# A change to a kernel

A Trainium2 kernel in raw Bass. Each change is traced through the code before it is run; then its result is given, and at the end why.

## The inputs

From the reference program:

~~~python
kernel_name = 'mk_macaron_d1_jaxref_r8_f149ac'
_drawn_inputs = setup_inputs
def setup_inputs(seed: int=0):
    np.random.seed(seed)
    _w = jnp.asarray
    def _L0_attn_setup():
        import jax, jax.numpy as jnp
        import numpy as np
        H = 512
        D = H // 4
        key = jax.random.key(seed)
        k1, k2, k3, k4, k5 = jax.random.split(key, 5)
        x = jax.random.normal(k1, (4, 512, H), dtype=jnp.float32)
        s_in = 1.0 / np.sqrt(H)
        Wqkv = jax.random.normal(k2, (H, 3 * D), dtype=jnp.float32) * s_in
        bqkv = jax.random.normal(k3, (3 * D,), dtype=jnp.float32) * 0.01
        Wo = jax.random.normal(k4, (D, H), dtype=jnp.float32) * (1.0 / np.sqrt(D))
        bo = jax.random.normal(k5, (H,), dtype=jnp.float32) * 0.01
        return {'x': x, 'Wqkv': Wqkv, 'bqkv': bqkv, 'Wo': Wo, 'bo': bo}
    _L0_attn_in = _L0_attn_setup()
    def _L0_ffn_setup():
        import jax, jax.numpy as jnp
        import numpy as np
        TOP_K = 2
        key = jax.random.key(seed)
        k0, k1, k2 = jax.random.split(key, 3)
        B, S, D, H, E = (4, 256, 512, 512, 8)
        sc = 1.0 / np.sqrt(D).astype(np.float32)
        x = jax.random.normal(k0, (B, S, D), dtype=jnp.float32)
        W_gate = jax.random.normal(k1, (D, E), dtype=jnp.float32) * sc
        b_gate = jnp.zeros((E,), dtype=jnp.float32)
        W_e = jax.random.normal(k2, (E, D, H), dtype=jnp.float32) * sc
        b_e = jnp.zeros((E, H), dtype=jnp.float32)
        return {'x': x, 'W_gate': W_gate, 'b_gate': b_gate, 'W_e': W_e, 'b_e': b_e}
    _L0_ffn_in = _L0_ffn_setup()
    _d = {'L0_attn_x': _L0_attn_in['x'], 'L0_attn_Wqkv': _L0_attn_in['Wqkv'], 'L0_attn_bqkv': _L0_attn_in['bqkv'], 'L0_attn_Wo': _L0_attn_in['Wo'], 'L0_attn_bo': _L0_attn_in['bo'], 'L0_ffn_W_gate': _L0_ffn_in['W_gate'], 'L0_ffn_b_gate': _L0_ffn_in['b_gate'], 'L0_ffn_W_e': _L0_ffn_in['W_e'], 'L0_ffn_b_e': _L0_ffn_in['b_e']}
    _x0 = _d['L0_attn_x']
    _d['L0_attn_x'] = jax.random.normal(jax.random.fold_in(jax.random.key(seed), 1), (4, 256, 512), dtype=_x0.dtype)
    del _x0
    return _d
def setup_inputs(seed=0):
    import zlib
    import numpy as np
    out = dict(_drawn_inputs(seed))
    spreads = {'L0_ffn_b_gate': (0.0, 0.1), 'L0_ffn_b_e': (0.0, 0.1)}
    factors = {'L0_attn_bqkv': 2.964, 'L0_attn_bo': 4.171}
    for name, (base, spread) in spreads.items():
        noise = np.random.default_rng([zlib.crc32(name.encode()), seed]).standard_normal(out[name].shape)
        drawn = base * np.exp(spread * noise) if base else spread * noise
        out[name] = jnp.asarray(drawn.astype(out[name].dtype))
    for name, factor in factors.items():
        out[name] = (out[name] * factor).astype(out[name].dtype)
    return out
~~~

## The kernel

This version passes the check below. Parts that the changes do not touch are left out, as marked.

~~~python
from contextlib import ExitStack
import concourse.bass as bass
from concourse import mybir
P = 128
ALU = mybir.AluOpType
ACT = mybir.ActivationFunctionType
F32 = mybir.dt.float32
F32R = mybir.dt.float32r
BF16 = mybir.dt.bfloat16
I32 = mybir.dt.int32
U32 = mybir.dt.uint32
AX_X = mybir.AxisListType.X
EPS = 1e-5
TOP_K = 2
def macaron_kernel(nc, x_in, w_qkv, b_qkv, w_o, b_o, w_gate, b_gate, w_e, b_e, out):
    B, S, H = x_in.shape
    E, _, HO = w_e.shape
    D = w_o.shape[0]
    T = B * S
    NT = T // P
    NC = H // P
    TB = S // P
    J = NT * TOP_K
    JB = TB * TOP_K
    NS = T * TOP_K // P + E - 1
    WE = NC * H
# ... lines 27 to 34 stand in the diff
    Q = P // NC
    assert S == 2 * P and D == P and HO == H and H == 512 and NT <= 8 and NT % 2 == 0
    assert T & (T - 1) == 0 and 3 < NA <= 6 and NS < OUT
    x_rows = x_in.rearrange("b s h -> (b s) h")
    out_rows = out.rearrange("b s h -> (b s) h")
    with ExitStack() as ctx:
        def sb(name, shape, dt=F32, at=ctx):
            return at.enter_context(nc.sbuf_tensor(name, shape, dt))
        def psum(name, shape):
            return ctx.enter_context(nc.psum_tensor(name, shape, F32))
        def sem(name):
            return ctx.enter_context(nc.semaphore(name))
# ... lines 47 to 49 left out
        XG = 3
        YB = 3
        ZB = 2
# ... lines 53 to 62 left out
        wqkv = sb("wqkv", [P, NC, 3 * D])
# ... lines 64 to 81 left out
        before = sb("before", [P, P], BF16)
        ones = sb("ones", [P, P], BF16)
        iota_e = sb("iota_e", [P, E])
        iota_r = sb("iota_r", [P, P], BF16)
# ... lines 86 to 95 left out
        rank_f = sb("rank_f", [P, J])
        rank_u = sb("rank_u", [P, J], U32)
        slot_r = sb("slot_r", [P, J], U32)
        rank_t = sb("rank_t", [P, J], U32)
# ... lines 100 to 105 left out
        sent = sb("sent", [1, TOP_K * YB], I32)
# ... lines 107 to 124 left out
                row_hot = sb("row_hot", [P, J, P], BF16, at=part)
# ... lines 126 to 130 left out
                xt_att = sb("xt_att", [P, NC, S], at=part)
# ... lines 132 to 160 left out
        def ypre_at(f, s):
            return (ypre_late if f else ypre)[:, s, :]
        def yrow_at(f, s):
            if f == 0:
                return yrow[:, s, :]
            return yrow_late[:] if s == YB - 1 else xn[:, s, :]
        def z_slot(i):
            return z_rows[:, i % ZB, :, :]
# ... lines 169 to 173 left out
        qk_ps = psum("qk_ps", [P, 512])
        v_ps = psum("v_ps", [P, 512])
# ... lines 176 to 178 left out
        y_ps = [y0_ps, qk_ps]
        gate_ps = g_ps[:, 0:S]
        logit_ps = g_ps[:, S:S + TB * P].rearrange("p (t c q) -> p t c q", t=TB, c=NC)
        rank = rk_ps[:, 0:(NT + 1) * E].rearrange("p (t e) -> p t e", e=E)
# ... lines 183 to 197 left out
        dve_step = sem("dve_step")
# ... lines 199 to 201 left out
        xn_made = sem("xn_made")
        xn_stored = [sem(f"xn_stored{s}") for s in range(NT)]
        tp_full = sem("tp_full")
        tp_copied = sem("tp_copied")
# ... lines 206 to 210 left out
        rank_done = sem("rank_done")
        rank_read = sem("rank_read")
        in_tile_made = sem("in_tile_made")
        mark_made = sem("mark_made")
        row_made = sem("row_made")
        row_hot_made = sem("row_hot_made")
# ... lines 217 to 220 left out
        gathered = [sem(f"gathered{s}") for s in range(XG)]
        xt_made = sem("xt_made")
        exp_done = sem("exp_done")
        ypre_made = sem("ypre_made")
        yrow_made = sem("yrow_made")
        scattered = [sem(f"scattered{s}") for s in range(YB)]
        z_in = [sem(f"z_loaded{s}") for s in range(ZB)]
# ... lines 228 to 234 stand in the diff
        qk_copied = sem("qk_copied")
        v_done = sem("v_done")
# ... lines 237 to 245 left out
        x_att = sem("x_att")
        out_stored = sem("out_stored")
        def of(kind, b):
            return [(kind, i) for i in range(TB * b, TB * (b + 1))]
        tp_uses = [u for b in range(B) for u in of("g0", b)] + [("exp0", t) for t in range(NS)]
        tp_uses += of("att", 0)
        norms = [u for b in range(B) for u in of("g0", b)] + of("att", 0) + of("att", 1)
        for b in range(B):
# ... lines 254 to 260 stand in the diff
            return n if n < NT else n % XN
        def xn_at(n):
# ... lines 263 to 268 left out
        LISTS = [(0, NS, J, g_ps), (0, NA, JA, v_ps), (NA, NS - NA, J, g_ps)]
        def marks(n):
            _, tiles, cols, _ = LISTS[n]
# ... lines 272 to 278 stand in the diff
        LO_IN_TILE = [2, 2, 2, 2, 1, 2]
        LOAD_AHEAD = 10
# ... lines 281 to 283 left out
        def split_lo(eng, n, done):
            eng.wait_ge(hi_made, n + 1)
            eng.tensor_tensor(half(wlo, n), half(raw, n), half(whi, n).bitcast(F32),
                              ALU.subtract).then_inc(done, 1)
        HEADS, STEP = (E, NA), 6
        LOOPS = [(NS - 1 - h) // STEP for h in HEADS]
        REST = [h + n * STEP for h, n in zip(HEADS, LOOPS)]
        def slot_uses(ring, s):
            return sum(1 for t in range(NS) if t % ring == s)
        block = ctx.enter_context(nc.Block())
        @block.sync
        def _(sp):
# ... lines 296 to 326 left out
            def wait_scatters(f, k):
# ... lines 328 to 332 left out
                for s in range(YB):
                    sp.wait_ge(scattered[s], counts[s])
            def z_from(f, k):
                return z_dram[f].rearrange("(k t p) h -> k p t h", k=TOP_K, p=P)[k]
            for k in range(TOP_K):
                wait_scatters(0, k)
                for i in range(TB):
                    sp.dma_start(z_slot(i)[:, k, :], z_from(0, k)[:, i, :]).then_inc(z_first[i][k], 16)
            for i in range(TB, NT):
                sp.wait_ge(x_ffn, i - ZB + 1)
# ... lines 343 to 348 stand in the diff
            for i in range(NT):
                sp.wait_ge(x_ffn, NT + i + 1)
                sp.dma_start(out_rows[i * P:(i + 1) * P, :], x[:, i, :]).then_inc(out_stored, 16)
            for s in range(YB):
                sp.wait_ge(scattered[s], 16 * 2 * slot_uses(YB, s))
            sp.wait_ge(out_stored, 16 * NT)
        @block.gpsimd
        def _(pool):
            steps = [0]
            def link(ins):
                steps[0] += 1
                ins.then_inc(const_step, 1)
                pool.wait_ge(const_step, steps[0])
# ... lines 362 to 392 left out
            def deviations(kind, b):
                n = norm_no[(kind, TB * b)]
                s = n % MR
                pool.wait_ge(var_made, n // TB + 1)
                if n >= MR:
                    pool.wait_ge(xn_made, n - MR + TB)
                pool.tensor_tensor(rstd[:, s:s + TB], var_eps[:, s:s + TB], neg_half[:], ALU.pow
                                   ).then_inc(rstd_made, 1)
# ... lines 401 to 407 left out
            def scatter(f, t):
# ... lines 409 to 412 left out
                ).then_inc(scattered[t % YB], 16)
            def experts(f):
                def listed(n, upto):
                    pool.wait_ge(tok_made, n + 1)
                    for s in range(NT):
                        pool.wait_ge(xn_stored[s], 16 * stores_from(s, upto))
                if f:
# ... lines 420 to 425 stand in the diff
                        listed(2, len(norms))
# ... lines 427 to 463 stand in the diff
            act.wait_ge(gate_zeroed, 2)
            act.dma_start(wg[:, :, 0:E], w_gate.rearrange("(c p) e -> p c e", p=P)).then_inc(gate_in, 16)
# ... lines 466 to 470 left out
            def store_xn(i):
                m = norm_no[("g1", i)]
                act.wait_ge(xn_made, m + 1)
                act.dma_start(xn_dram[1][i * P:(i + 1) * P, :], xn_at(m)
                              ).then_inc(xn_stored[xn_slot(m)], 16)
            def normalise(i):
                act.wait_ge(off_made, i // TB + 1)
                act.activation(xn_at(i), x[:, i, :], ACT.Identity, bias=off[:, i:i + 1],
                               scale=rstd[:, i:i + 1]).then_inc(xn_made, 1)
# ... lines 480 to 490 left out
            def copy_logits(f, b):
                m = f * B + b
                act.wait_ge(gate_done, m + 1)
                if m:
                    act.wait_ge(logit_done, m)
                act.activation(logit_t[:], gate_ps, ACT.Identity, bias=bg[:]).then_inc(gate_copied, 1)
            def copy_att(b):
                for i in range(TB * b, TB * (b + 1)):
                    n = use_no[("att", i)]
                    if b:
                        act.wait_ge(v_done, b)
                    act.wait_ge(tp_full, n + 1)
                    act.activation(xt_att[:, :, (i % TB) * P:(i % TB + 1) * P],
                                   tp_ps[n % 2][:].rearrange("p (c t) -> p c t", c=NC),
                                   ACT.Copy).then_inc(tp_copied, 1)
            def mark_partition(n):
# ... lines 507 to 513 stand in the diff
                        act.wait_ge(exp_done, done)
# ... lines 515 to 541 stand in the diff
                        split_hi(hi_left.pop(0))
                with act.Fori(first, LOOPS[f]) as r:
# ... lines 544 to 550 stand in the diff
                act.wait_ge(qk_done, b + 1)
                if b:
                    act.wait_ge(score_done, b)
                for j in range(2):
                    act.activation(qk[:, j, :], qk_ps[:, j * S:(j + 1) * S], ACT.Identity,
                                   bias=bqk[:, j:j + 1]).then_inc(qk_copied, 1)
            def softmax(b):
# ... lines 558 to 561 left out
                for q in range(TB):
                    act.activation(prob[:, q, :], sp_ps[:, q * S:(q + 1) * S], ACT.Exp,
                                   bias=nmax[:, q:q + 1], scale=SCALE,
# ... lines 565 to 585 left out
            copy_att(0)
            copy_qk(0)
# ... lines 588 to 618 stand in the diff
            def warm_up(n, bank=rk_ps):
                for _ in range(n):
                    pe.matmul(bank[:], ones[:], ones[:].unsqueeze(1).broadcast_to([P, 4, P]),
                              start=True, stop=True)
            def transpose_xn(kind, b):
                for i in range(TB * b, TB * (b + 1)):
                    n, m = use_no[(kind, i)], norm_no[(kind, i)]
                    pe.wait_ge(xn_made, m + 1)
# ... lines 627 to 635 left out
            exp_uses = {n: int(kind[-1]) * NS + t for n, (kind, t) in enumerate(tp_uses) if kind[:3] == "exp"}
            def gate(f, b):
                pe.wait_ge(tp_copied, use_no[(f"g{f}", TB * (b + 1) - 1)] + 1)
                if f * B + b:
                    pe.wait_ge(logit_read, f * B + b)
                for c in range(NC):
                    last = pe.matmul(gate_ps[c * Q:(c + 1) * Q, :], wg[:, c, :], xt_gate[:, c, :],
                                     start=True, stop=True)
                last.then_inc(gate_done, 1)
            def transpose_logits(f, b):
                pe.wait_ge(gate_copied, f * B + b + 1)
                for i in range(TB):
                    last = pe.transpose(logit_ps[:, i, :, :].rearrange("p c q -> p (c q)"),
                                        logit_t[:, i * P:(i + 1) * P], ident[:])
                last.then_inc(logit_done, 1)
            def count(f, b):
                pe.wait_ge(onehot_made, f * B + b + 1)
                if b:
                    pe.wait_ge(rank_read, f * (B + 1) + b)
                elif f:
                    pe.wait_ge(rank_read, B + 1)
                if f and b == B - 1:
                    pe.wait_ge(rank_read, f * (B + 1) + b + 1)
                for i in range(TB * b, TB * (b + 1)):
                    for k in range(TOP_K):
# ... lines 661 to 663 left out
                        last = pe.matmul(rank[:, i + 1:NT + 1, :], ones[:], rest,
                                         start=False, stop=(i == NT - 1 and k == TOP_K - 1),
                                         skip_group_check=True)
                last.then_inc(rank_done, 1)
            def token_list(n):
                _, tiles, cols, bank = LISTS[n]
                pe.wait_ge(mark_made, 2 * (n + 1))
                for j in range(cols):
                    if j % JB == 0:
                        pe.wait_ge(row_hot_made, ((n > 0) * J + j) // JB + 1)
                    last = pe.matmul(list_at(tiles, bank), row_hot[:, j, :], marks(n)[1][:, :, j, :],
                                     start=(j == 0), stop=(j == cols - 1))
# ... lines 676 to 682 stand in the diff
                    for c in range(NC):
                        last = pe.transpose(tp_ps[(n0 + t) % 2][:, c * P:(c + 1) * P],
                                            xg_at(f, t % XG)[:, c * P:(c + 1) * P], ident[:])
                    last.then_inc(tp_full, 1)
                def product(t, tile_no, copied, made, read, between=None):
                    e = pe.value_load(eid[0:1, bass.ds(tile_no, 1)], min_val=0, max_val=E - 1)
                    pe.wait_ge(tp_copied, copied)
                    if read is not None:
                        pe.wait_ge(ypre_made, read)
                    if f == 0 and t < E:
# ... lines 693 to 699 stand in the diff
                    for rows, w in ((hi, whi), (hi, wlo), (lo, whi)):
                        if rows is lo:
                            if between is not None:
                                between()
                            pe.wait_ge(xt_made, made)
                        for c in range(NC):
                            last = pe.matmul(y_ps[t % 2][:], rows[:, c * P:(c + 1) * P],
                                             w[:, bass.ds(e * WE + c * H, H)],
                                             start=(n == 0), stop=(rows is lo and c == NC - 1))
                            n += 1
# ... lines 710 to 733 stand in the diff
                    tile(t)
                if f:
                    pe.wait_ge(eid_made, 3)
                with pe.Fori(0, LOOPS[f]) as r:
                    for j in range(STEP):
                        t = HEADS[f] + j
# ... lines 740 to 770 stand in the diff
                    pe.wait_ge(ot_copied, b)
                for q in range(TB):
                    last = pe.matmul(sp_ps[:, q * S:(q + 1) * S], qk[:, 0, q * P:(q + 1) * P],
                                     qk[:, 1, :], start=True, stop=True)
                last.then_inc(score_done, 1)
            def transpose_prob(b):
                pe.wait_ge(prob_made, TB * (b + 1))
                for k in range(TB):
                    for q in range(TB):
                        last = pe.transpose(sp_ps[:, k * S + q * P:k * S + (q + 1) * P],
                                            prob[:, q, k * P:(k + 1) * P], ident[:])
                last.then_inc(pt_done, 1)
            def mix_v(b):
                pe.wait_ge(pt_copied, b + 1)
                pe.wait_ge(v_made, b + 1)
                for k in range(TB):
# ... lines 787 to 798 stand in the diff
            warm_up(12)
            for b in range(B):
# ... lines 801 to 816 left out
            pe.wait_ge(z_first[0][0], 16)
            warm_up(WARM_ATT)
# ... lines 819 to 866 stand in the diff
            steps = [0]
            def step(ins):
                steps[0] += 1
                ins.then_inc(dve_step, 1)
                return steps[0]
            def link(ins):
                dve.wait_ge(dve_step, step(ins))
# ... lines 874 to 909 left out
            def choose(f, b):
# ... lines 911 to 916 left out
                for i in range(TB):
                    dve.wait_ge(dve_step, tops[i])
                    last = step(dve.max_index(topi[:, i, :], top[:, i, :], logit[:, i, :]))
                dve.wait_ge(dve_step, last)
                dve.tensor_tensor(onehot[:, TB * b:TB * (b + 1), :, :],
                                  iota_e[:].unsqueeze(1).unsqueeze(1).broadcast_to([P, TB, TOP_K, E]),
                                  topi[:, :, 0:TOP_K].unsqueeze(3).broadcast_to([P, TB, TOP_K, E]),
                                  ALU.is_equal).then_inc(onehot_made, 1)
                tiles = slice(TB * b, TB * (b + 1))
# ... lines 926 to 928 left out
                dve.wait_ge(dve_step, placed)
                step(dve.scalar_tensor_tensor(
# ... lines 931 to 969 stand in the diff
                link(dve.tensor_tensor(passed[:, 0:tiles], iota_t[0:1, 0:tiles].unsqueeze(2).broadcast_to([1, tiles, E]),
                                       ends.unsqueeze(1).broadcast_to([1, tiles, E]), ALU.is_ge))
                link(dve.tensor_reduce(eid_f[:, first:first + tiles], passed[:, 0:tiles], AX_X, ALU.add))
                dve.tensor_scalar(eid[:, first:first + tiles], eid_f[:, first:first + tiles], float(E - 1), None,
                                  ALU.min).then_inc(eid_made, 1)
# ... lines 975 to 1040 left out
            def tile_starts(f):
# ... lines 1042 to 1055 left out
                rank_row(B - 1).then_inc(row_made, 1)
                dve.wait_ge(dve_step, tile_step)
                tile_step = step(dve.tensor_tensor(excl[:], incl[:], ntile[:], ALU.subtract))
                step(rank_tile(B - 1))
                dve.wait_ge(dve_step, tile_step)
            def slots(f):
                link(dve.tensor_tensor(picked[:], onehot[:], excl[:].unsqueeze(1).unsqueeze(1)
                                       .broadcast_to([P, NT, TOP_K, E]), ALU.mult))
                link(dve.tensor_reduce(start_t[:], picked[:].rearrange("p t k e -> p (t k) e"), AX_X, ALU.add))
                link(dve.tensor_tensor(slot_t[:], start_t[:], rank_t[:], ALU.add))
# ... lines 1066 to 1072 stand in the diff
                                      xt_hi_at(f, t % 2).bitcast(F32), ALU.subtract).then_inc(xt_made, 1)
                def bias(t, tile_no, done, used):
                    e = dve.value_load(eid[0:1, bass.ds(tile_no, 1)], min_val=0, max_val=E - 1)
                    dve.wait_ge(exp_done, done)
                    if used is not None:
                        dve.wait_ge(yrow_made, used)
                    dve.tensor_tensor(ypre_at(f, t % 2), y_ps[t % 2][:],
# ... lines 1080 to 1104 stand in the diff
                    tile(t)
                    if f and t == NA - 1:
# ... lines 1107 to 1109 left out
                with dve.Fori(0, LOOPS[f]) as r:
                    for j in range(STEP):
                        t = HEADS[f] + j
                        lo_rows(t + 1, r * STEP + (n0 + t + 2))
                        bias(t, r * STEP + t, r * STEP + (f * NS + t + 1), r * STEP + (f * NS + t - 1))
# ... lines 1115 to 1129 stand in the diff
                if b >= 2:
                    dve.wait_ge(ot_done, b - 1)
                dve.tensor_tensor(v_ring[b % 2][:], v_ps[:, 0:TB * D].rearrange("p (t d) -> p t d", t=TB),
                                  bv_bc[:].unsqueeze(1).broadcast_to([P, TB, D]), ALU.add
                                  ).then_inc(v_made, 1)
# ... lines 1135 to 1168 left out
            for s in range(YB):
                dve.wait_ge(scattered[s], 16 * slot_uses(YB, s))
            add_bv(0)
            def score_max(b):
                dve.wait_ge(score_done, b + 1)
                if b:
# ... lines 1175 to 1184 stand in the diff
                    dve.scalar_tensor_tensor(out=x[:, i, :], in0=y_ps[q][:], scalar=pinv[:, q:q + 1],
                                             in1=x[:, i, :], op0=ALU.mult, op1=ALU.add).then_inc(x_att, 1)
            for b in range(B - 1):
                score_max(b)
                if b:
                    dve.wait_ge(x_att, TB * b)
                    moments("g1", b - 1)
                if b + 2 < B:
                    add_z_batch(b + 2)
                if b:
# ... lines 1195 to 1223 stand in the diff
            experts(1)
            for i in range(0, NT, 2):
# ... lines 1226 to 1228 left out
            for i in range(NT):
                dve.wait_ge(lower_added, i // 2 + 1)
                dve.wait_ge(z_half_in[1][i // 2], 16)
                dve.tensor_tensor(x[:, i, :], x[:, i, :], z_half(1, i, 1)[:, 0, :], ALU.add).then_inc(x_ffn, 1)
_INS = ['L0_attn_x', 'L0_attn_Wqkv', 'L0_attn_bqkv', 'L0_attn_Wo', 'L0_attn_bo',
        'L0_ffn_W_gate', 'L0_ffn_b_gate', 'L0_ffn_W_e', 'L0_ffn_b_e']
def kernel(**inputs):
# ... lines 1236 to 1241 left out
    for name in _INS:
        a = _np.ascontiguousarray(inputs[name])
        arrays[f"in_{name}_dram"] = a
        args.append(nc.dram_tensor(f"in_{name}_dram", a.shape, _mybir.dt.from_np(a.dtype),
# ... lines 1246 to 1251 left out
~~~

## The check

Each version is built for the chip and then run in the instruction-level simulator with its race detector on. The run must end, and the outputs must be finite and agree with the reference within bounds. A version can fail by a data race, a semaphore race, a deadlock, NaN or inf, wrong values, a read of memory that it has not written, or a refusal by the build. The simulator fills memory that was never written with NaN and refuses most reads of bytes that still belong to an earlier tile. The race detector takes semaphore waits and drains, with what follows from them, as order. Queue order serves between TensorE's matmuls and transposes, except in the row-tile case below; on another engine it does not order a compute instruction's write after an earlier compute instruction's read, whatever the distance. It also counts as data races, when nothing orders them, two engines on one PSUM bank and 32-partition quadrant, reads included; two matmuls from different row tiles of one tiling mode into one bank and quadrant; and two Pool instructions in which different Q7 cores both read or both write the same 16 partitions, the cores being counted from each operand's start partition. A wait on an engine's compute instruction covers its earlier compute instructions. Most reads of SBUF or PSUM bytes last written under another tensor's name are refused, padding included.

## Change 1, to the kernel above

~~~diff
--- before.py
+++ after.py
@@ -27,8 +27,7 @@
     SCALE = float(D) ** -0.5
     HALF_MEAN = 0.5 / TOP_K
     NO_PAIR = 2 * TOP_K * T
-    NB = 2
-    NY = NS - NB
+    NY = (NS - 1, NS - 2)
     JA = (NT - TB) * TOP_K
     NA = -(-(JA * P - E * (P - 1)) // P)
     OUT = 64
@@ -228,7 +227,6 @@
         z_half_in = [[sem(f"z_half_loaded{k}_{i}") for i in range(NT // 2)] for k in range(TOP_K)]
         lower_added = sem("lower_added")
         z_first = [[sem(f"z_first{i}_{k}") for k in range(TOP_K)] for i in range(TB)]
-        z_summed = sem("z_summed")
         x_ffn = sem("x_ffn")
         bo_added = sem("bo_added")
         qk_done = sem("qk_done")
@@ -254,7 +252,7 @@
             tp_uses += (of("att", b + 1) if b + 1 < B else []) + (of("g1", b - 1) if b else [])
             norms += (of("g1", b - 1) if b else []) + (of("att", b + 2) if b + 2 < B else [])
         norms += of("g1", B - 1)
-        tp_uses += of("g1", B - 1) + [("exp1", t) for t in range(NS)]
+        tp_uses += [("exp1", 0)] + of("g1", B - 1) + [("exp1", t) for t in range(1, NS)]
         use_no = {u: n for n, u in enumerate(tp_uses)}
         norm_no = {u: n for n, u in enumerate(norms)}
         def xn_slot(n):
@@ -272,7 +270,7 @@
             if n == 1:
                 return in_tile_a[:], mark_a[:]
             return in_tile[:, 0:cols, 0:tiles], mark[:, :, 0:cols, 0:tiles]
-        WARM = [16, 4, 0]
+        WARM = [16, 10, 0]
         WARM_ATT = 14
         HI_AHEAD = 10
         LO_AHEAD = 5
@@ -343,6 +341,9 @@
                 sp.dma_start(z_slot(i), z_dram[0].rearrange("(k t p) h -> t p k h", k=TOP_K, p=P)[i]
                              ).then_inc(z_in[i % ZB], 16)
             for k in range(TOP_K):
+                if k == 0:
+                    for s in range(XG):
+                        sp.wait_ge(gathered[s], 16 * 2 * slot_uses(XG, s))
                 wait_scatters(1, k)
                 for i in range(0, NT, 2):
                     sp.dma_start(z_half(k, i, 2), z_from(1, k)[:, i:i + 2, :]).then_inc(z_half_in[k][i // 2], 16)
@@ -420,6 +421,8 @@
                     pool.wait_ge(v_done, B)
                 listed(f, norm_no[("g1", NT - TB)] if f else NT)
                 for t in range(XG + 1):
+                    if f and t == 2:
+                        deviations("g1", B - 1)
                     gather(f, t)
                 for t in range(NS):
                     if f and t + XG + 1 == NA:
@@ -427,37 +430,25 @@
                     if t + XG + 1 < NS:
                         gather(f, t + XG + 1)
                     scatter(f, t)
-            def sum_z(i):
-                pool.wait_ge(z_in[i % ZB], 16 * (i // ZB))
-                z = z_slot(i)
-                pool.tensor_tensor(z[:, 0, :], z[:, 0, :], z[:, 1, :], ALU.add).then_inc(z_summed, 1)
             def add_bo(b):
+                pool.wait_ge(xn_made, norm_no[("att", min(TB * (b + 2), NT) - 1)] + 1)
                 for i in range(TB * b, TB * (b + 1)):
-                    pool.wait_ge(xn_made, norm_no[("att", i)] + 1)
                     pool.tensor_tensor(x[:, i, :], x[:, i, :], bo_bc[:], ALU.add).then_inc(bo_added, 1)
-            def attention_input(b):
-                for i in range(TB * b, TB * (b + 1)):
-                    sum_z(i)
-                deviations("att", b)
             for b in range(B):
                 deviations("g0", b)
             experts(0)
             pool.wait_ge(att_in, 16 * ATT_LOADS)
             deviations("att", 0)
-            pool.wait_ge(xn_made, norm_no[("att", TB - 1)] + 1)
-            attention_input(1)
+            deviations("att", 1)
             add_bo(0)
-            add_bo(1)
             for b in range(B):
-                if b + 2 < B:
-                    for i in range(TB * (b + 2), TB * (b + 3)):
-                        sum_z(i)
                 if b:
                     deviations("g1", b - 1)
                 if b + 2 < B:
                     deviations("att", b + 2)
-                    add_bo(b + 2)
-            deviations("g1", B - 1)
+                    add_bo(b + 1)
+                if b + 2 == B:
+                    add_bo(B - 1)
             experts(1)
         @block.scalar
         def _(act):
@@ -507,7 +498,7 @@
                 act.wait_ge(in_tile_made, n + 1)
                 act.activation(marks(n)[1][:, 0], marks(n)[0], ACT.Identity, scale=part_id[:]).then_inc(mark_made, 1)
             def experts(f):
-                n0 = use_no[(f"exp{f}", 0)]
+                n0 = use_no[(f"exp{f}", 1)] - 1
                 def hi_rows(t, full, done):
                     act.wait_ge(tp_full, full)
                     if done is not None:
@@ -515,27 +506,31 @@
                     act.activation(xt_hi_at(f, t % 2), tp_ps[(n0 + t) % 2][:], ACT.Copy
                                    ).then_inc(tp_copied, 1)
                 def relu(t, made, sent):
-                    if t < NY:
+                    if t < NY[f]:
                         act.wait_ge(ypre_made, made)
                     else:
                         act.wait_ge(exp_done, f * NS + t + 1)
                     if sent is not None:
                         act.wait_ge(scattered[t % YB], sent)
-                    act.activation(yrow_at(f, t % YB), ypre_at(f, t % 2) if t < NY else y_ps[t % 2][:], ACT.Relu,
+                    act.activation(yrow_at(f, t % YB), ypre_at(f, t % 2) if t < NY[f] else y_ps[t % 2][:], ACT.Relu,
                                    scale=HALF_MEAN).then_inc(yrow_made, 1)
                 def sent(t):
                     return 16 * (f * slot_uses(YB, t % YB) + t // YB)
                 def tile(t):
                     if t + 1 < NS:
                         hi_rows(t + 1, n0 + t + 2, f * NS + t or None)
-                    if f and t == 1:
+                    if f and t == 0:
+                        copy_logits(1, B - 1)
+                    if f and t == 2:
                         mark_partition(2)
-                    relu(t, f * NY + t + 1, sent(t) or None)
+                    relu(t, f * NY[0] + t + 1, sent(t) or None)
                 head, first = HEADS[f], 0 if f == 0 else 1
                 hi_left = list(range(HI_AHEAD, 2 * E)) if f == 0 else []
                 if f:
                     act.wait_ge(wo_done, TB * B)
-                hi_rows(0, n0 + 1, None)
+                hi_rows(0, use_no[(f"exp{f}", 0)] + 1, None)
+                if f:
+                    copy_gate(1, B - 1)
                 for t in range(head + first * STEP):
                     tile(t)
                     if hi_left:
@@ -544,7 +539,7 @@
                     for j in range(STEP):
                         t = head + j
                         hi_rows(t + 1, r * STEP + (n0 + t + 2), r * STEP + (f * NS + t))
-                        relu(t, r * STEP + (f * NY + t + 1), r * (16 * STEP // YB) + sent(t))
+                        relu(t, r * STEP + (f * NY[0] + t + 1), r * (16 * STEP // YB) + sent(t))
                 for t in range(REST[f], NS):
                     tile(t)
             def copy_qk(b):
@@ -588,31 +583,29 @@
             for b in range(B):
                 if b + 1 < B:
                     copy_att(b + 1)
-                else:
-                    copy_logits(1, b - 2)
-                    copy_qk(b)
-                    copy_gate(1, b - 1)
-                    copy_logits(1, b - 1)
                 if b == 0:
                     for s in range(YB):
                         act.wait_ge(scattered[s], 16 * slot_uses(YB, s))
+                if b == B - 1:
+                    copy_logits(1, b - 2)
                 softmax(b)
                 if b == B - 2:
                     copy_logits(1, b - 2)
-                if b + 2 < B:
+                if b + 1 < B:
                     copy_qk(b + 1)
                 act.wait_ge(pt_done, b + 1)
                 if b:
                     act.wait_ge(ot_done, b)
                 act.activation(pt[:].rearrange("p t s -> p (t s)"), sp_ps[:], ACT.Copy
                                ).then_inc(pt_copied, 1)
+                if b == B - 1:
+                    copy_gate(1, b - 1)
                 act.wait_ge(ot_done, b + 1)
                 act.activation(ot, sp_ps[:, 0:S], ACT.Copy).then_inc(ot_copied, 1)
                 if 0 < b < B - 1:
                     copy_gate(1, b - 1)
+            copy_logits(1, B - 2)
             mark_partition(1)
-            copy_gate(1, B - 1)
-            copy_logits(1, B - 1)
             experts(1)
         @block.tensor
         def _(pe):
@@ -676,7 +669,7 @@
                 last.then_inc(list_done, 1)
                 warm_up(WARM[n], sp_ps)
             def experts(f):
-                n0 = use_no[(f"exp{f}", 0)]
+                n0 = use_no[(f"exp{f}", 1)] - 1
                 def transposes(t, landed, free_sem, free):
                     pe.wait_ge(gathered[t % XG], landed)
                     pe.wait_ge(free_sem, free)
@@ -693,7 +686,7 @@
                         pe.wait_ge(hi_made, 2 * (t + 1))
                         pe.wait_ge(lo_made, 2 * (t + 1))
                     n = 0
-                    if t >= NY:
+                    if t >= NY[f]:
                         pe.matmul(y_ps[t % 2][:], ident[:], be_bc[:, bass.ds(e * H, H)], start=True, stop=False)
                         n = 1
                     hi, lo = xt_hi_at(f, t % 2), xt_lo_at(f, t % 2)
@@ -710,24 +703,36 @@
                     last.then_inc(exp_done, 1)
                 def landed(t):
                     return 16 * (f * slot_uses(XG, t % XG) + t // XG + 1)
+                def next_transposes(t):
+                    last = use_no[(f"exp{f}", t)] - 2
+                    if t >= 2 and last in exp_uses:
+                        transposes(t, landed(t), xt_made, exp_uses[last] + 1)
+                    else:
+                        transposes(t, landed(t), tp_copied, last + 1)
                 def inside(t):
-                    if t == 0:
-                        transposes(1, landed(1), tp_copied, n0)
-                        if f:
-                            count(1, B - 1)
-                    if f and t == 2:
+                    if f == 0 and t == 0:
+                        next_transposes(1)
+                    if f and t == 0:
+                        transpose_xn("g1", B - 1)
+                    if f and t == 1:
+                        transpose_logits(1, B - 1)
+                    if f and t == 3:
                         token_list(2)
                     if f and t == NA - 1:
-                        transposes(t + 1, landed(t + 1), xt_made, f * NS + t)
+                        next_transposes(t + 1)
                 def tile(t):
-                    if t and t + 1 < NS and not (f and t == NA - 1):
-                        transposes(t + 1, landed(t + 1), xt_made, f * NS + t)
-                    product(t, t, n0 + t + 1, f * NS + t + 1, f * NY + t - 1 if f or t >= 2 else None,
-                            lambda: inside(t))
-                transposes(0, landed(0), tp_copied, n0 - 1)
-                if f:
-                    transpose_logits(1, B - 1)
-                else:
+                    if t and t + 1 < NS and not (f and t in (1, NA - 1)):
+                        next_transposes(t + 1)
+                    product(t, t, use_no[(f"exp{f}", t)] + 1, f * NS + t + 1,
+                            f * NY[0] + t - 1 if f or t >= 2 else None, lambda: inside(t))
+                    if f and t == 0:
+                        next_transposes(1)
+                        gate(1, B - 1)
+                    if f and t == 1:
+                        count(1, B - 1)
+                        next_transposes(2)
+                next_transposes(0)
+                if f == 0:
                     warm_up(3)
                 pe.wait_ge(eid_made, f + 1)
                 for t in range(HEADS[f]):
@@ -740,31 +745,30 @@
                         transposes(t + 1, r * (16 * STEP // XG) + landed(t + 1), xt_made,
                                    r * STEP + (f * NS + t))
                         product(t, r * STEP + t, r * STEP + (n0 + t + 1), r * STEP + (f * NS + t + 1),
-                                r * STEP + (f * NY + t - 1))
+                                r * STEP + (f * NY[0] + t - 1))
                 for t in range(REST[f], NS):
                     tile(t)
-            def project_qk(b, j):
-                if j == 0:
-                    pe.wait_ge(tp_copied, use_no[("att", TB * (b + 1) - 1)] + 1)
-                    if b:
-                        pe.wait_ge(qk_copied, 2 * b)
-                    else:
-                        pe.wait_ge(yrow_made, NS)
-                    if b >= 2:
-                        pe.wait_ge(x_att, TB * (b if b == B - 1 else b - 1))
-                for c in range(NC):
-                    last = pe.matmul(qk_ps[:, j * S:(j + 1) * S], wqkv[:, c, j * D:(j + 1) * D],
-                                     xt_att[:, c, :], start=(c == 0), stop=(c == NC - 1))
-                if j:
-                    last.then_inc(qk_done, 1)
-            def project_v(b, i):
-                if b and i == 0:
+            def project_qk(b):
+                pe.wait_ge(tp_copied, use_no[("att", TB * (b + 1) - 1)] + 1)
+                if b:
+                    pe.wait_ge(qk_copied, 2 * b)
+                else:
+                    pe.wait_ge(yrow_made, NS)
+                if b >= 2:
+                    pe.wait_ge(x_att, TB * (b - 1))
+                for j in range(2):
+                    for c in range(NC):
+                        last = pe.matmul(qk_ps[:, j * S:(j + 1) * S], wqkv[:, c, j * D:(j + 1) * D],
+                                         xt_att[:, c, :], start=(c == 0), stop=(c == NC - 1))
+                last.then_inc(qk_done, 1)
+            def project_v(b):
+                if b:
                     pe.wait_ge(v_made, b)
-                for c in range(NC):
-                    last = pe.matmul(v_ps[:, i * D:(i + 1) * D], xt_att[:, c, i * P:(i + 1) * P],
-                                     wqkv[:, c, 2 * D:3 * D], start=(c == 0), stop=(c == NC - 1))
-                if i == TB - 1:
-                    last.then_inc(v_done, 1)
+                for i in range(TB):
+                    for c in range(NC):
+                        last = pe.matmul(v_ps[:, i * D:(i + 1) * D], xt_att[:, c, i * P:(i + 1) * P],
+                                         wqkv[:, c, 2 * D:3 * D], start=(c == 0), stop=(c == NC - 1))
+                last.then_inc(v_done, 1)
             def scores(b):
                 pe.wait_ge(qk_copied, 2 * (b + 1))
                 if b:
@@ -787,12 +791,14 @@
                     last = pe.matmul(sp_ps[:, 0:S], v_ring[b % 2][:, k, :], pt[:, k, :],
                                      start=(k == 0), stop=(k == TB - 1))
                 last.then_inc(ot_done, 1)
-            def project_out(b):
+            def project_out(b, between=None):
                 pe.wait_ge(ot_copied, b + 1)
-                pe.wait_ge(qk_copied, 2 * (b + 2 if b + 2 < B else b + 1))
+                pe.wait_ge(qk_copied, 2 * min(b + 2, B))
                 if b:
                     pe.wait_ge(x_att, TB * b)
                 for q in range(TB):
+                    if q and between is not None:
+                        between()
                     pe.matmul(y_ps[q][:], ot[:, q * P:(q + 1) * P], wo[:], start=True, stop=True
                               ).then_inc(wo_done, 1)
             pe.wait_ge(const_made, PE_CONSTS)
@@ -819,48 +825,36 @@
             pe.wait_ge(att_in, 16 * ATT_LOADS)
             transpose_xn("att", 0)
             warm_up(2)
-            for j in range(2):
-                project_qk(0, j)
-            for i in range(TB):
-                project_v(0, i)
+            project_qk(0)
+            project_v(0)
             for b in range(B - 1):
                 transpose_xn("att", b + 1)
                 scores(b)
-                if b == B - 2:
+                if b >= 2:
                     gate(1, b - 2)
-                    warm_up(2, v_ps)
+                project_qk(b + 1)
+                if b >= 2:
                     transpose_logits(1, b - 2)
-                else:
-                    for j in range(2):
-                        project_qk(b + 1, j)
                 transpose_prob(b)
-                if b < B - 2:
-                    for i in range(TB):
-                        project_v(b + 1, i)
+                project_v(b + 1)
                 mix_v(b)
                 if b:
                     transpose_xn("g1", b - 1)
                 project_out(b)
+                if b >= 2:
+                    count(1, b - 2)
             b = B - 1
-            count(1, b - 3)
             gate(1, b - 2)
-            project_qk(b, 0)
+            scores(b)
             transpose_logits(1, b - 2)
-            project_qk(b, 1)
+            transpose_prob(b)
             transpose_xn("g1", b - 1)
+            mix_v(b)
             count(1, b - 2)
-            scores(b)
             gate(1, b - 1)
-            project_v(b, 0)
-            transpose_logits(1, b - 1)
-            project_v(b, 1)
-            transpose_prob(b)
+            project_out(b, lambda: transpose_logits(1, b - 1))
             count(1, b - 1)
-            mix_v(b)
-            project_out(b)
             token_list(1)
-            transpose_xn("g1", b)
-            gate(1, b)
             experts(1)
         @block.vector
         def _(dve):
@@ -931,39 +925,39 @@
                     out=place_at[:, tiles, :], in0=place_at[:, tiles, :], scalar=float(T),
                     in1=place_id[:, pair_columns(b)].rearrange("p (t k) -> p t k", k=TOP_K),
                     op0=ALU.mult, op1=ALU.add))
-            def pair_columns(b):
-                return slice(JB * b, JB * (b + 1))
-            def pick_rank(f, b):
-                tiles = slice(TB * b, TB * (b + 1))
-                dve.wait_ge(rank_done, f * B + b + 1)
+            def pair_columns(b, n=1):
+                return slice(JB * b, JB * (b + n))
+            def pick_rank(f, b, n=1):
+                tiles = slice(TB * b, TB * (b + n))
+                dve.wait_ge(rank_done, f * B + b + n)
                 dve.tensor_tensor(picked[:, tiles], onehot[:, tiles],
-                                  rank[:, tiles, :].unsqueeze(2).broadcast_to([P, TB, TOP_K, E]),
-                                  ALU.mult).then_inc(rank_read, 1)
-            def sum_rank(b):
-                tiles = slice(TB * b, TB * (b + 1))
-                return dve.tensor_reduce(rank_f[:, pair_columns(b)],
+                                  rank[:, tiles, :].unsqueeze(2).broadcast_to([P, n * TB, TOP_K, E]),
+                                  ALU.mult).then_inc(rank_read, n)
+            def sum_rank(b, n=1):
+                tiles = slice(TB * b, TB * (b + n))
+                return dve.tensor_reduce(rank_f[:, pair_columns(b, n)],
                                          picked[:, tiles].rearrange("p t k e -> p (t k) e"), AX_X, ALU.add)
-            def rank_to_int(b):
-                return dve.tensor_copy(rank_u[:, pair_columns(b)], rank_f[:, pair_columns(b)])
-            def rank_row(b):
-                return dve.tensor_single_scalar(slot_r[:, pair_columns(b)], rank_u[:, pair_columns(b)],
+            def rank_to_int(b, n=1):
+                return dve.tensor_copy(rank_u[:, pair_columns(b, n)], rank_f[:, pair_columns(b, n)])
+            def rank_row(b, n=1):
+                return dve.tensor_single_scalar(slot_r[:, pair_columns(b, n)], rank_u[:, pair_columns(b, n)],
                                                 P - 1, ALU.bitwise_and)
-            def rank_tile(b):
-                return dve.tensor_single_scalar(rank_t[:, pair_columns(b)], rank_u[:, pair_columns(b)],
+            def rank_tile(b, n=1):
+                return dve.tensor_single_scalar(rank_t[:, pair_columns(b, n)], rank_u[:, pair_columns(b, n)],
                                                 P.bit_length() - 1, ALU.logical_shift_right)
-            def split_rank(f, b):
-                pick_rank(f, b)
-                dve.wait_ge(rank_read, f * (B + 1) + b + 1)
-                link(sum_rank(b))
-                link(rank_to_int(b))
-                rank_row(b).then_inc(row_made, 1)
-                step(rank_tile(b))
-            def row_hots(f, b):
-                dve.wait_ge(row_made, f * B + b + 1)
-                dve.tensor_tensor(row_hot[:, pair_columns(b), :],
-                                  iota_r[:].unsqueeze(1).broadcast_to([P, JB, P]),
-                                  slot_r[:, pair_columns(b)].unsqueeze(2).broadcast_to([P, JB, P]),
-                                  ALU.is_equal).then_inc(row_hot_made, 1)
+            def split_rank(f, b, n=1):
+                pick_rank(f, b, n)
+                dve.wait_ge(rank_read, f * (B + 1) + b + n)
+                link(sum_rank(b, n))
+                link(rank_to_int(b, n))
+                rank_row(b, n).then_inc(row_made, n)
+                step(rank_tile(b, n))
+            def row_hots(f, b, n=1):
+                dve.wait_ge(row_made, f * B + b + n)
+                dve.tensor_tensor(row_hot[:, pair_columns(b, n), :],
+                                  iota_r[:].unsqueeze(1).broadcast_to([P, n * JB, P]),
+                                  slot_r[:, pair_columns(b, n)].unsqueeze(2).broadcast_to([P, n * JB, P]),
+                                  ALU.is_equal).then_inc(row_hot_made, n)
             def tile_experts(n):
                 first, tiles, _, _ = LISTS[n]
                 ends = bounds[0:1, 1, :] if n == 1 else incl[0:1, :]
@@ -1066,7 +1060,7 @@
                 in_tiles(2 * f, slot_t[:])
                 row_hots(f, B - 1)
             def experts(f):
-                n0 = use_no[(f"exp{f}", 0)]
+                n0 = use_no[(f"exp{f}", 1)] - 1
                 def lo_rows(t, copied):
                     dve.wait_ge(tp_copied, copied)
                     dve.tensor_tensor(xt_lo_at(f, t % 2), tp_ps[(n0 + t) % 2][:],
@@ -1080,25 +1074,25 @@
                                       be_bc[:, bass.ds(e * H, H)], ALU.add).then_inc(ypre_made, 1)
                 halves = list(range(LO_AHEAD, 2 * E)) if f == 0 else []
                 def tile(t):
-                    if f and t == 0:
+                    if f and t == 1:
+                        choose(1, B - 1)
                         tile_starts(1)
+                    if f and t == 3:
+                        tokens(2)
+                        tile_experts(2)
                     if t + 1 < NS:
                         lo_rows(t + 1, n0 + t + 2)
-                    if f and t == 2:
-                        tokens(2)
-                        tile_experts(2)
+                    if t < NY[f]:
+                        bias(t, t, f * NS + t + 1, f * NS + t - 1 if f or t >= 2 else None)
+                    if f and t == 1:
+                        slots(1)
+                    if f and t == 3:
                         count_sent(1)
-                    if t < NY:
-                        bias(t, t, f * NS + t + 1, f * NS + t - 1 if f or t >= 2 else None)
-                    if f and t == 0:
-                        slots(1)
                     if f == 0 and t < len(LO_IN_TILE):
                         for _ in range(LO_IN_TILE[t]):
                             split_lo(dve, halves.pop(0), lo_made)
                 dve.wait_ge(eid_made, f + 1)
-                if f:
-                    choose(1, B - 1)
-                lo_rows(0, n0 + 1)
+                lo_rows(0, use_no[(f"exp{f}", 0)] + 1)
                 for t in range(HEADS[f]):
                     if f == 0 and t % (E // 2) == 0:
                         dve.wait_ge(be_in[t // (E // 2)], 16)
@@ -1115,15 +1109,17 @@
                 for t in range(REST[f], NS):
                     tile(t)
             def add_z(i):
-                if i < TB:
-                    dve.wait_ge(z_first[i][1], 16)
+                dve.wait_ge(z_first[i][1], 16)
+                dve.tensor_tensor(x[:, i, :], x[:, i, :], z_slot(i)[:, 1, :], ALU.add).then_inc(x_ffn, 1)
+            def add_z_batch(b):
+                tiles = range(TB * b, TB * (b + 1))
+                lower = []
+                for i in tiles:
+                    dve.wait_ge(z_in[i % ZB], 16 * (i // ZB))
+                    lower.append(step(dve.tensor_tensor(x[:, i, :], x[:, i, :], z_slot(i)[:, 0, :], ALU.add)))
+                for i, done in zip(tiles, lower):
+                    dve.wait_ge(dve_step, done)
                     dve.tensor_tensor(x[:, i, :], x[:, i, :], z_slot(i)[:, 1, :], ALU.add).then_inc(x_ffn, 1)
-                else:
-                    dve.wait_ge(z_summed, i - TB + 1)
-                    dve.tensor_tensor(x[:, i, :], x[:, i, :], z_slot(i)[:, 0, :], ALU.add).then_inc(x_ffn, 1)
-            def add_z_batch(b):
-                for i in range(TB * b, TB * (b + 1)):
-                    add_z(i)
                 dve.wait_ge(x_ffn, TB * (b + 1))
             def add_bv(b):
                 dve.wait_ge(v_done, b + 1)
@@ -1175,10 +1171,11 @@
                     dve.wait_ge(prob_made, TB * b)
                 link(dve.tensor_reduce(smax[:], sp_ps[:].rearrange("p (q k) -> p q k", q=TB), AX_X, ALU.max))
                 dve.tensor_scalar(nmax[:], smax[:], -SCALE, None, ALU.mult).then_inc(nmax_made, 1)
-            def add_attention(b):
+            def invert_sums(b):
                 dve.wait_ge(prob_made, TB * (b + 1))
                 link(dve.reciprocal(pinv[:], psumrow[:]))
-                for q in range(TB):
+            def add_attention(b, first=0, end=TB):
+                for q in range(first, end):
                     i = TB * b + q
                     dve.wait_ge(bo_added, i + 1)
                     dve.wait_ge(wo_done, i + 1)
@@ -1195,29 +1192,30 @@
                     normalise("g1", b - 1)
                 if b + 2 < B:
                     moments("att", b + 2)
-                    add_bv(b + 1)
+                add_bv(b + 1)
+                if b + 2 < B:
                     normalise("att", b + 2)
-                else:
+                if b >= 2:
                     choose(1, b - 2)
+                invert_sums(b)
                 add_attention(b)
             b = B - 1
             dve.wait_ge(x_att, TB * b)
             moments("g1", b - 1)
+            score_max(b)
+            normalise("g1", b - 1)
             choose(1, b - 2)
-            normalise("g1", b - 1)
-            split_rank(1, b - 3)
-            score_max(b)
-            row_hots(1, b - 3)
-            split_rank(1, b - 2)
+            invert_sums(b)
+            split_rank(1, b - 3, 2)
+            row_hots(1, b - 3, 2)
             choose(1, b - 1)
-            add_bv(b)
-            row_hots(1, b - 2)
+            add_attention(b, 0, 1)
             slots_early()
             row_hots(1, b - 1)
-            add_attention(b)
+            add_attention(b, 1)
+            tokens(1)
             dve.wait_ge(x_att, TB * B)
             moments("g1", b)
-            tokens(1)
             tile_experts(1)
             normalise("g1", b)
             leave_early()
~~~

### Trace

1. The hunks, in the diff's order:
   - `NY` becomes `(NS - 1, NS - 2)`; `z_summed` goes.
   - `tp_uses` puts `("exp1", 0)` before `g1` of batch 3.
   - `WARM[1]` becomes 10.
   - Sync waits on all `gathered` before `z_half`.
   - Pool moves `deviations("g1", B - 1)` into `experts(1)`, drops `sum_z` and regroups `add_bo`.
   - ACT changes `n0`, `NY[f]`, and the places of `copy_gate`, `copy_logits`, `copy_qk`.
   - PE gets `next_transposes`, a new `inside`, whole `project_qk`/`project_v`, and a new order of `gate`, `transpose_logits`, `count`.
   - DVE gets an `n` argument on the rank helpers (`rank_done`, `rank_read`, `row_made`, `row_hot_made`), a two-step `add_z_batch`, `invert_sums`, and a new order in the last batch.

2. Constants: B=4, TB=2, NT=8, NC=4, J=16, JB=4, NS=23, JA=12. NA=ceil(520/128)=5, HEADS=(8,5), LOOPS=[2,2], REST=[20,17], NY=(22,21). Tile 21 of f=0 now takes the `ypre` path on ACT and DVE alike, and PE adds the bias by matmul only for `t >= NY[f]`, so tile 22. The loops cover t=8..19 and 5..16, all below NY. The f=1 base `f * NY[0]` is 22, equal to the f=0 increments of `ypre_made`. The counts agree.

3. Transpose uses: g0 0..7, exp0 8..30, att0 31,32, att1 33,34, att2 35,36, g1_0 37,38, att3 39,40, g1_1 41,42, g1_2 43,44, exp1/0 is 45, g1_3 46,47, exp1/1.. 48... The new n0 is 8 for f=0 and 47 for f=1. Does tile 0 land in the right bank? Use 45 has parity 1 and (47+0)%2=1, so yes. ACT waits `tp_full` 46 for it, then copies 46 and 47, then waits 49 for tile 1. These match the PE order. `gather`'s wait for a free slot is left out, so its form cannot be judged.

4. Does tile 0 of `experts(1)` block? PE issues the hi products, then `transpose_xn("g1", 3)`, then the lo products, then `next_transposes(1)` with `tp_copied >= 47`, then `gate(1, 3)` with 48. ACT does `hi_rows(0)`, `copy_gate(1,3)` and `hi_rows(1)`, and only then waits `gate_done` 8 in `copy_logits`. DVE does `lo_rows(0)` on 46, `lo_rows(1)` on 49 and `bias(0)` on `exp_done` 24. No cycle appears. At tile 1 `transpose_logits` needs `gate_copied` 8, signalled before ACT's `relu(0)`; `choose(1,3)` follows, then `count(1,3)`.

5. Is `x` safe without `sum_z`? For i=2,3 DVE waits `z_in[i % ZB]` at 16, and for i=4,5 at 32. It adds half 0, waits on that `dve_step`, then adds half 1 with `x_ffn`. Sync reloads a slot at `x_ffn >= i - 1`, so i=4 waits 3, which is tile 2's second add and covers its first. This closes.

6. Pool: `add_bo(0)` waits `xn_made` 12, `add_bo(1)` 14, `add_bo(2)` and `add_bo(3)` 18. DVE's `add_attention(1)` needs `bo_added` 4, given after `normalise("att", 2)`, which comes in DVE's b=0 trip. `add_attention(3)` needs 8, given in Pool's b=2 trip. Deviations keep the order of `norms`. No cycle. The added Sync waits count both rounds of gathers and Pool does not wait on Sync's later loads there.

7. The rank chain. PE issues `count(1, b - 2)` in the loop trip b=2, which is `count(1, 0)`. It takes `elif f: pe.wait_ge(rank_read, B + 1)`, so 5, and raises `rank_done` from 4 to 5. After the loop, with b=3, PE runs `gate(1,1)`, `scores(3)`, `transpose_logits(1,1)`, `transpose_prob(3)`, `transpose_xn("g1",2)`, `mix_v(3)` and then `count(1, 1)`. Its unchanged code reads `if b: pe.wait_ge(rank_read, f * (B + 1) + b)`, which is 5+1=6.

8. Who brings `rank_read` to 6? DVE with b=3 runs `score_max(3)`, `normalise("g1",2)`, `choose(1,1)`, `invert_sums(3)` and then `split_rank(1, b - 3, 2)`. Its `pick_rank(1, 0, 2)` begins with `dve.wait_ge(rank_done, f * B + b + n)` = 4+0+2 = 6. Only after that wait does it issue the multiply that carries `.then_inc(rank_read, n)`.

9. Could `rank_read` already stand at 6 after round f=0? The passing `split_rank(1, 0)` waits `rank_read >= 6` straight after its own increment of 1, as the guard for the sum that reads `picked`. A start of 6 would let that guard pass before the pick, and `count(1,0)` takes 5 as the end of round 0. The last count wants 9 = 5 + three picks + one more read in `slots_early`. Round 0 therefore ends at 5. `slots_early` stands after `split_rank` and `choose(1,2)` in DVE's program, so it cannot help.

10. Could `rank_done` reach 6 some other way? The only printed increment is the last matmul of `count`, one per call. Calls before this point are four for f=0 and `count(1,0)`, giving 5. The next call is the one held in step 7.

11. The old order had `split_rank(1, 0)` wait `rank_done` 5 and raise `rank_read` to 6 before `count(1,1)` needed it; fusing both picks removes that handshake's middle step while the PE wait stays. PE then holds at `rank_read >= 6` and DVE at `rank_done >= 6`. The waits sit in each engine's stream, so neither passes it. The DVE queue is strict FIFO, as the Trainium skill's page "TensorE: Matmul & The Clock Gate" states.

12. Does either side stop earlier? `mix_v(3)` needs `pt_copied` 4 from ACT and `v_made` 4, given by `add_bv(3)` in DVE's b=2 trip. ACT's last `softmax` needs `nmax_made` from `score_max(3)`, before the stuck point. Both engines reach the cycle.

13. Other places: `project_out(b)` with `qk_copied` min(b+2,4)*2 matches ACT's `copy_qk(b + 1)` for b<3. `add_attention(3,0,1)` before `slots_early` only waits `wo_done` 7, signalled after `count(1,1)`.

14. Ranking: the cycle between `count(1, 1)` and `split_rank(1, 0, 2)` holds on every schedule, since each semaphore stands at 5 and each engine demands 6. The left-out gather wait is at most a possible fault and mostly concerns later work. The forecast is a deadlock in the last attention batch.

Verdict before the run: it deadlocks (chance of passing: 4 in 100).

### Result

The version deadlocked.

~~~text
DeadlockException: Deadlock detected!
simulate(): machine quiescent with 21 timeline(s) still parked — deadlock:
  Core 0: DVE waits for PE, PE waits for DVE.
  The program has branches, so an instruction said to be still to come may never run.
  Core 0: DVE is stuck at I-4982 (EventSemaphore, just before kernel.py:933): rank_done (Sem153) is 5 and must be >= 6. PE I-2868 (Matmult, kernel.py:657) would add 1, but comes 7 instructions after I-2861, where PE is stuck; 2 more instructions would add to it.
  Core 0: PE is stuck at I-2861 (Matmult, kernel.py:654): rank_read (Sem154) is 5 
~~~

## Trying a fix

Steps 7 to 11 found this: DVE holds in `split_rank(1, 0, 2)` with `rank_done` 5 against 6, and PE in `count(1, 1)` with `rank_read` 5, the message being cut before its target. The fused pick needs both counts, so PE's wait for a read between them must go.

~~~diff
--- before.py
+++ after.py
@@ -644,5 +644,5 @@
             def count(f, b):
                 pe.wait_ge(onehot_made, f * B + b + 1)
-                if b:
+                if b > f:
                     pe.wait_ge(rank_read, f * (B + 1) + b)
                 elif f:
~~~

With `b > f`, `count(1, 1)` waits for `rank_read` 5, the end of round 0, and raises `rank_done` to 6. The fused pick then brings `rank_read` to 7, exactly what `count(1, 2)` demands, so no rank matmul overlaps the read. Round 0 keeps its waits. The main risk is a second fault hidden behind the deadlock: the reordered start of `experts(1)`, or the left-out slot waits in `gather` and `transpose_xn`. Chance of passing: 66 in 100.

The patched version passed the check.

The run confirms that `b > f` cures the fault, and shows no second one in the reordered start of `experts(1)`; the patched version was not run on a chip. It adds no order and gives up no part of the change: the fused pick stays, and only `count(1, 1)` waits for less. The printed code shows no other place to mend: `count(1, 2)` waits for 7, which the fused pick supplies. The reads that `count(1, 3)` waits for stand in left-out lines of `slots_early`, and for them the pass is the evidence.

## Why change 1 failed

The rule, that a wait must not need an increment issued behind the other side's wait when that wait in turn needs an increment issued behind this one, follows from the code and the message. A chip would hang too: both semaphore waits are in the program, and the Trainium skill's hang guide lists unsatisfiable waits as a cause.

The trace in hindsight. The trace's forecast was right; steps 7 and 8 decided it.

One side remark is loose in a way the code corrects. Step 13 says `add_attention(3,0,1)` "only waits `wo_done` 7"; the code also has `dve.wait_ge(bo_added, i + 1)`, which is 7 for i=6. Step 6 had the supply for it, so nothing turns on this.

The failing run bears out step 9: PE passed the wait for 5 and stopped at the next one, so `rank_read` stood at 5 after round 0. Step 9's ninth read in `slots_early` rested on left-out lines. The gather wait left open in step 3 is no fault that the check finds: the patched version passes with that code unchanged.

To carry over. When two consumer steps are fused so that one wait asks for the producer's second result, recount every producer wait that asked for the consumer's first increment before making that second result.
